# A change to a kernel

A Trainium2 kernel in raw Bass. Each change is traced through the code before it is run; then its result is given, and at the end why.

## The inputs

From the reference program:

~~~python
kernel_name = 'mk_gps_d1_gnn_r32_877eb1'
~~~

The reference program's inputs, by name, type and shape:

~~~text
x: float32 [625, 768]
src: int32 [10625]
dst: int32 [10625]
L0_gnn_W1s: float32 [768, 768]
L0_gnn_b1s: float32 [768]
L0_gnn_W1d: float32 [768, 768]
L0_gnn_b1d: float32 [768]
L0_gnn_attn1: float32 [8, 96]
L0_gnn_ln1_w: float32 [768]
L0_gnn_ln1_b: float32 [768]
L0_gnn_Wos: float32 [768, 768]
L0_gnn_bos: float32 [768]
L0_gnn_Wod: float32 [768, 768]
L0_gnn_bod: float32 [768]
L0_gnn_attno: float32 [1, 768]
L0_gnn_lno_w: float32 [768]
L0_gnn_lno_b: float32 [768]
L0_mix_qkv_w: float32 [2304, 768]
L0_mix_qkv_b: float32 [2304]
L0_mix_proj_w: float32 [768, 768]
L0_mix_proj_b: float32 [768]
L0_mix_proj_mat: float32 [256, 64]
L0_ffn_gate_weight: float32 [8, 768]
L0_ffn_gate_bias: float32 [8]
L0_ffn_w1: float32 [8, 512, 768]
L0_ffn_w2: float32 [8, 768, 512]
L0_ffn_w3: float32 [8, 512, 768]
L0_ffn_sw1: float32 [512, 768]
L0_ffn_sw2: float32 [768, 512]
L0_ffn_sw3: float32 [512, 768]
~~~

## The kernel

This version passes the check below. Parts that the changes do not touch are left out, as marked.

~~~python
from contextlib import ExitStack
import concourse.bass as bass
from concourse import mybir
ACT = mybir.ActivationFunctionType
ALU = mybir.AluOpType
AX = mybir.AxisListType
F32 = mybir.dt.float32
F32R = mybir.dt.float32r
F16 = mybir.dt.float16
I32 = mybir.dt.int32
N = 625
P = 125
T = N // P
D = 768
KC = D // 128
HALF = D // 2
TP = 626
EDGES = 10625
EP = 128
ET = -(-EDGES // EP)
FULL = EDGES // EP
LAST_ROWS = -(-(EDGES - EP * FULL) // 16) * 16 or EP
SPREAD = 12
G = 5
W = 6
# ... lines 26 to 31 stand in the diff
Z_HEADS = 5
DX = D + HEADS1
MH = 12
MD = 64
MF = 256
EXPERTS = 9
ROUTED = EXPERTS - 1
CAP = 128
DE_SLOTS = 8
PROJ_STEPS = 5 + 2 * T
PROJ_FROM = 66
TREE = N // 2
BL = CAP // 128
JOBS_MIN = -(-2 * N // CAP) // 2 * 2
JOBS = -(-((2 * N + ROUTED * (CAP - 1)) // CAP) // 2) * 2
NB = (JOBS + 2) * BL
INTER = 512
IC = INTER // 128
LN_EPS = 1e-5
NEG = -1.0e30
BIG = 1.0e30
PIECE = 1536
def build(nc, x, src, dst, W1s, b1s, W1d, b1d, attn1, ln1_w, ln1_b, Wos, bos, Wod, bod, attno, lno_w,
          lno_b, qkv_wT, qk_bcols, v_brow, proj_wT, proj_b, proj_matT, gate_wT, gate_bias, moe_w, out):
    ctx = ExitStack()
    with ctx:
        def sem(name):
            return ctx.enter_context(nc.semaphore(name))
        def sb(name, shape, dt, stack=ctx):
            return stack.enter_context(nc.sbuf_tensor(name, shape, dt))
        def zone(tensors):
            with ExitStack() as here:
                return [sb(name, shape, dt, here) for name, shape, dt in tensors]
        def dram(name, shape, dt=F32):
            return nc.dram_tensor(name, shape, dt, kind="Internal").ap()
        WL = [DX, D + 1]
        table_src = [dram(f"table_src{l}", (N, WL[l])) for l in range(2)]
        table_dst = [dram(f"table_dst{l}", (N + 1, WL[l])) for l in range(2)]
        HL = [HEADS1, 1]
        dense_logits = [dram(f"dense_logits{l}", (CELLS, HL[l])) for l in range(2)]
        xf_rows = dram("xf_rows", (N, D))
        y_rows = dram("y_rows", (2 * N + 128, D))
        ident = sb("ident", [128, 128], F32)
        iota_i = sb("iota_i", [128, TP], I32)
        iota_h = sb("iota_h", [128, TP], F16)
# ... lines 77 to 92 left out
        den = sb("den", [P, T, HEADS1], F32)
        rden = sb("rden", [P, T, HEADS1], F32)
        mix_rden = sb("mix_rden", [P, T, MH], F32)
        qk_bias = sb("qk_bias", [128, 2 * KC], F32)
        cw = sb("cw", [P, T, EXPERTS], F32)
        gate_s = sb("gate_s", [P, T, 8], F32)
        gate_k = sb("gate_k", [P, T, 8], F32)
        gate_r = sb("gate_r", [P, T, 8], F32)
        gate_t = sb("gate_t", [P, T, 8], F32)
        gate_g = sb("gate_g", [P, T, 4], F32)
        gate_b = sb("gate_b", [P, 8], F32)
        gate_w_raw = sb("gate_w_raw", [128, KC, 8], F32)
        gate_w_hi = sb("gate_w_hi", [128, KC, 8], F32R)
        gate_w_lo = sb("gate_w_lo", [128, KC, 8], F32R)
        ones_row = sb("ones_row", [1, P], F32)
        token_i = sb("token_i", [P, T, 2, 2], I32)
        token_f = sb("token_f", [P, T, 2, 2], F32)
        empty_i = sb("empty_i", [128, 1], I32)
        empty_f = sb("empty_f", [128, 1], F32)
        choice = sb("choice", [P, 3, T, 2], F32)
        block_hot = sb("block_hot", [P, 2 * T, NB], F32)
        empty_row = sb("empty_row", [128, NB], F32)
        place = sb("place", [P, T, 8], F32)
        step_f = sb("step_f", [P, T, 8], F32)
        routed = sb("routed", [P, T, 8], F32)
        numbers = sb("numbers", [P, 128], F32)
        job_count = sb("job_count", [P, 8], F32)
        job_end = sb("job_end", [P, 9], F32)
        job_cmp = sb("job_cmp", [P, JOBS + 1, 8], F32)
        job_expert_f = sb("job_expert_f", [P, JOBS + 1], F32)
        job_expert = sb("job_expert", [P, JOBS + 1], I32)
        jobs_i = sb("jobs_i", [P, 2], I32)
        blocks_f = sb("blocks_f", [P, T, 8], F32)
        list_block = sb("list_block", [P, T, 8], F32)
        before = sb("before", [P, T + 1, 8], F32)
        lower = sb("lower", [P, P], F32)
        ones = sb("ones", [P, P], F32)
        lst = sb("lst", [128, NB, 4], I32)
        gather_i = sb("gather_i", [128, BL], I32)
        scatter_i = sb("scatter_i", [128, BL], I32)
        counts, rows = zone([("counts", [P, T, N], F32), ("rows", [128, 4, D], F32)])
        (hid,) = zone([("hid", [128, 2, IC, TP], F32R)])
# ... lines 135 to 140 stand in the diff
        xt = sb("xt", [128, T * D], F32)
        xt_v = xt[:, 0:KC * N].rearrange("p (k n) -> p k n", k=KC)
        x2 = xt[0:P, :].rearrange("p (t d) -> p t d", t=T)
        (at,) = zone([("at", [128, 2, KC, TP], F32R)])
        mix_qt, mix_kt, mix_v, mix_kp, mix_kv = zone([
            ("mix_qt", [128, 2, N], F32), ("mix_kt", [128, 2, N], F32), ("mix_v", [P, 2, T, 2, MD + 1], F32),
            ("mix_kp", [P, 2, T, MF], F32), ("mix_kv", [128, 2, 2, MD + 1], F32)])
        de, dl_b, dl_a, dl_c, _, dpt1, tree, elu_o_t, elu_m_t = zone([
            ("de", [P, DE_SLOTS, N], F32), ("dl_b", [128, N * 8], F32), ("dl_a", [128, N * 8], F32), ("dl_c", [128, N * 8], F32),
            ("under_raw", [P, 2 * KC * TP + 4 * KC * HALF + 2 * KC * HALF - DE_SLOTS * N - 3 * N * 8], F32), ("dpt", [P, 4 * N], F32),
            ("tree", [P, TREE * 8], F32), ("elu_o", [P, D], F32), ("elu_m", [P, D], F32)])
        dl1_all = (dl_a, dl_b, dl_c)
        dl1 = tuple(v[0:P, :] for v in dl1_all)
        (atg,) = zone([("atg", [128, 2, KC, CAP], F32R)])
        sb("zone_a", [128, 2 * KC * TP], F32)
        wp0, wp1, wraw0, wraw1, fd_stage = zone([
            ("wp0", [128, 2, KC, HALF], F32R), ("wp1", [128, 2, KC, HALF], F32R),
            ("wraw0", [128, KC, HALF], F32), ("wraw1", [128, KC, HALF], F32), ("fd_stage", [P, T, DX], F32)])
        ring_s, ring_d, hot_s, hot_d = zone([
            ("ring_s", [EP, G, DX], F32), ("ring_d", [EP, G, DX], F32),
            ("hot_s", [EP, G, TP], F16), ("hot_d", [EP, G, TP], F16)])
        _, mix_w, pmt, v_row, mix_qp, mix_out = zone([
            ("under_ring", [P, 2 * G * DX], F32), ("mix_w", [128, 2, KC, 3 * 128], F32),
            ("pmt", [128, MF], F32), ("v_row", [1, D], F32), ("mix_qp", [128, 2, 2, N], F32),
            ("mix_out", [P, T, MH, MD + 1], F32)])
        _, wp8, wraw9, wp9 = zone([
            ("under_ring2", [P, 2 * G * DX], F32), ("wp8", [128, 2, KC, HALF], F32R),
            ("wraw9", [128, KC, HALF], F32), ("wp9", [128, 2, KC, HALF], F32R)])
        _, neg = zone([
            ("under_neg", [P, 6 * KC * HALF + T * DX], F32), ("neg", [128, NEG_W], F32)])
        dl2_all, dpt2, elu_o2, elu_m2 = zone([
            ("dl2", [128, T, N], F32), ("dpt2", [P, 4 * N], F32), ("elu_o2", [P, D], F32), ("elu_m2", [P, D], F32)])
        _, gnn, _, xf = zone([
            ("under_gnn", [P, 2 * G * DX], F32), ("gnn", [P, T, D], F32),
            ("under_xf", [P, 6 * 6 * INTER - 2 * G * DX - 2 * T * D], F32), ("xf", [P, T, D], F32)])
        (we,) = zone([("we", [128, 6, 6 * INTER], F32R)])
        _, eraw, silu = zone([("under_we", [128, 6 * 6 * INTER], F32), ("eraw", [128, 3, PIECE], F32),
                              ("silu", [128, 2, TP], F32)])
        (y_in_all,) = zone([("y_in", [128, T, 2, D], F32)])
        dl2, y_in = dl2_all[0:P], y_in_all[0:P]
        raws = [eraw[:, 0, :], eraw[:, 1, :], eraw[:, 2, :], raw3[:, :], raw4[:, :], raw5[:, :]]
        sb("zone_c", [128, 6 * 6 * INTER + 3 * PIECE + 2 * TP - T * D], F32)
        (wraw8,) = zone([("wraw8", [128, KC, HALF], F32)])
        wp, wraw = [wp0, wp1] * 4 + [wp8, wp9], [wraw0, wraw1] * 4 + [wraw8, wraw9]
        b1_all = sb("b1", [128, T, D], F32)
        b1 = b1_all[0:P]
        ps = ctx.enter_context(nc.psum_tensor("ps", [128, 8, 512], F32))
        x_loaded = [sem(f"x_loaded{t}") for t in range(T)]
        idx_loaded, const_ready, pads_ready = sem("idx_loaded"), sem("const_ready"), sem("pads_ready")
        edge_f_ready, edge_tr_full, idx_ready = sem("edge_f_ready"), sem("edge_tr_full"), sem("idx_ready")
        mix_ones = sem("mix_ones")
        small_loaded = sem("small_loaded")
        rows_loaded = {name: sem("rows_" + name) for name in ("gat1", "ln1", "attn2", "gat2s", "gat2d", "ln2", "proj")}
        ln_var, ln_std, ln_done = sem("ln_var"), sem("ln_std"), sem("ln_done")
        tr_full, tr_hi, tr_lo = sem("tr_full"), sem("tr_hi"), sem("tr_lo")
        raw_loaded = [sem(f"raw_loaded{i}") for i in range(2)]
        w_hi, w_lo = sem("w_hi"), sem("w_lo")
        mm_full, mm_used = sem("mm_full"), sem("mm_used")
        src_written = [sem(f"src_written{l}") for l in range(2)]
        dst_written = [sem(f"dst_written{l}") for l in range(2)]
        pool_turn = sem("pool_turn")
        pool_const = sem("pool_const")
        neg_ready, filled = sem("neg_ready"), [sem(f"filled{l}") for l in range(2)]
        gathered = [sem(f"gathered{j}") for j in range(G)]
        ext_ready, att_scaled = sem("ext_ready"), sem("att_scaled")
        z_ready, mul_ready = [sem(f"z_ready{l}") for l in range(2)], [sem(f"mul_ready{l}") for l in range(2)]
        bias_joined, x_biased = sem("bias_joined"), sem("x_biased")
        z_moved, z2_moved = sem("z_moved"), sem("z2_moved")
        edge_done = [sem(f"edge_done{l}") for l in range(2)]
        scattered = [sem(f"scattered{w}") for w in range(W)]
        hot_square, hot_d_ready = sem("hot_square"), sem("hot_d_ready")
        hot_ready, hot_used, counts_ready = sem("hot_ready"), sem("hot_used"), sem("counts_ready")
        dl_loaded = [[sem(f"dl_loaded{l}_{i}") for i in range((3, T)[l])] for l in range(2)]
        max_ready = [sem(f"max_ready{l}") for l in range(2)]
        exp_ready = [sem(f"exp_ready{l}") for l in range(2)]
        probs_ready = [sem(f"probs_ready{l}") for l in range(2)]
        pt_full = [sem(f"pt_full{l}") for l in range(2)]
        pt_copied = [sem(f"pt_copied{l}") for l in range(2)]
        agg_full = [sem(f"agg_full{l}") for l in range(2)]
        elu_min = [sem(f"elu_min{l}") for l in range(2)]
        elu_max = [sem(f"elu_max{l}") for l in range(2)]
        elu_exp = [sem(f"elu_exp{l}") for l in range(2)]
        out_ready = [sem(f"out_ready{l}") for l in range(2)]
        mixc_loaded = sem("mixc_loaded")
        mixw_loaded = [sem(f"mixw_loaded{i}") for i in range(2)]
        mix_full, mix_used = sem("mix_full"), sem("mix_used")
# ... lines 227 to 232 stand in the diff
        dispatch_const, xf_stored = sem("dispatch_const"), sem("xf_stored")
        routed_ready, place_full, place_read = sem("routed_ready"), sem("place_full"), sem("place_read")
        jobs_ready, entries_ready, list_full, list_ready = (sem(n) for n in ("jobs_ready", "entries_ready", "list_full", "list_ready"))
        landed = sem("landed")
        gather_i_ready, scatter_i_ready = sem("gather_i_ready"), sem("scatter_i_ready")
        xg_loaded, ht_full = sem("xg_loaded"), sem("ht_full")
        tg_full, tg_hi, tg_lo, w1_used = sem("tg_full"), sem("tg_hi"), sem("tg_lo"), sem("w1_used")
        y_loaded = [sem(f"y_loaded{t}") for t in range(T)]
        sum_done = sem("sum_done")
        up_hi, up_lo, w2_hi, w2_lo = (sem(n) for n in ("up_hi", "up_lo", "w2_hi", "w2_lo"))
        up_full, silu_done, hid_f, hid_hi, hid_lo = (sem(n) for n in
            ("up_full", "silu_done", "hid_f", "hid_hi", "hid_lo"))
        down_full, down_used = sem("down_full"), sem("down_used")
        out_stored = sem("out_stored")
        step = sem("step")
        astep = sem("astep")
        def pt_psum(u):
            return ps[0:P, 2 * (u % 2):2 * (u % 2) + 2, :].rearrange("p a b -> p (a b)")[:, 512 - 4 * P:512 + P]
        z_ps = ps[:, 7, 0:Z_HEADS * DH1]
        z2_ps = ps[:, 6:8, :].rearrange("p a b -> p (a b)")[:, 0:D]
        def tr_psum(n, t):
            if n == 0:
                b = 2 * ((t + 2) % 4)
            elif n == 1:
                b = 6
            else:
                b = 2 * (t % 2) if n == 3 else 4
            return (ps[:, b:b + 2, :].rearrange("p a b -> p (a b)")[:, 512 - 4 * P:512 + 2 * P]
                    .rearrange("p (k n) -> p k n", k=KC))
        def first(g):
            return isinstance(g, int) and g == 0
        def jobs(eng, start, body, finish):
            start()
            for g in range(2):
                body(g)
            with eng.Fori(1, JOBS_MIN // 2) as m:
                for parity in range(2):
                    body(2 * m + parity)
            eng.wait_ge(jobs_ready, 1)
            count = eng.value_load(jobs_i[0:1, 0:1], min_val=JOBS_MIN, max_val=JOBS)
            with eng.Fori(JOBS_MIN // 2, JOBS // 2) as m:
# ... lines 274 to 287 left out
        cell_rows = [[dense_logits[l][t * P * N:(t * P + 128) * N, :].rearrange("(p s) h -> p (s h)", p=128) for t in range(T)]
# ... lines 289 to 303 left out
        def _(sp):
# ... lines 305 to 330 left out
            def store_table(l, n):
                table, rows_of, written = ((table_src[l], fs, src_written[l]), (table_dst[l], fd_stage, dst_written[l]))[n]
                for t in range(T):
# ... lines 334 to 337 left out
                    if n == 1 and t == 0:
                        sp.dma_start(table[N:N + 1, :], rows_of[0:1, 0, 0:WL[l]]).then_inc(written, 16)
# ... lines 340 to 398 left out
            def store_xf():
                for t in range(T):
                    sp.wait_ge(ln_done, 2 * T + t + 1)
                    for a, b in PARTS:
                        sp.dma_start(xf_rows[t * P + a:t * P + b, :], xf[a:b, t, :]).then_inc(xf_stored, 16)
            sp.wait_ge(mm_used, 50)
            for q in range(6):
# ... lines 406 to 409 left out
                if q >= 4:
                    sp.wait_ge(up_lo, q - 3)
                load_piece(ROUTED, q, q % 4)
            def load_pieces(g, qs):
                at_job = slice(g, g + 1) if isinstance(g, int) else bass.ds(g, 1)
                e = sp.value_load(job_expert[0:1, at_job], min_val=0, max_val=ROUTED)
                for q in qs:
# ... lines 417 to 419 left out
                    elif not first(g):
                        sp.wait_ge(up_lo, 4 * g + q + 1)
                    elif q < 2:
                        sp.wait_ge(w2_lo, q + 1)
                    else:
                        sp.wait_ge(up_lo, q + 1)
# ... lines 426 to 450 left out
        def _(pool):
            pool.memset(ident[:, :], 0.0).then_inc(const_ready, 1)
            pool.wait_ge(const_ready, 1)
            pool.affine_select(out=ident[:, :], in_=ident[:, :], compare_op=ALU.not_equal, fill=1.0, base=0,
                               pattern=[[-1, 128]], channel_multiplier=1).then_inc(const_ready, 1)
            pool.iota(iota_i[:, :], pattern=[[1, TP]], base=0, channel_multiplier=0).then_inc(const_ready, 1)
            pool.memset(eps_ln[:, :], LN_EPS).then_inc(const_ready, 1)
            pool.iota(edge_i[:, 0, :], pattern=[[1, EP]], base=0, channel_multiplier=0)
            pool.iota(edge_i[:, 1, :], pattern=[[0, EP]], base=N, channel_multiplier=0).then_inc(pads_ready, 1)
# ... lines 460 to 463 left out
            pool.iota(empty_i[:, :], pattern=[[0, 1]], base=2 * N + 1, channel_multiplier=1)
# ... lines 465 to 540 left out
        def _(act):
# ... lines 542 to 549 left out
            def transposed_hi(n, t):
                cols = slice(t * P, (t + 1) * P)
                act.wait_ge(tr_full, n * T + t + 1)
                if n == 0:
                    act.copy(xt_v[:, :, cols], tr_psum(n, t))
                act.copy(at[:, 0, :, cols], tr_psum(n, t)).then_inc(tr_hi, 1)
            def weights_hi(qs):
                for q in qs:
# ... lines 558 to 560 left out
                    act.copy(wp[q][:, 0, :, :], wraw[q][:, :, :]).then_inc(w_hi, 1)
# ... lines 562 to 583 left out
            def rows_of_dst(t):
# ... lines 585 to 589 left out
                act.copy(z_ps, ring_d[:, t % G, 0:Z_HEADS * DH1]).then_inc(z_moved, 1)
# ... lines 591 to 596 left out
            for c in range(T):
                act.copy(counts[:, c, 0:512], ps[0:P, c, :])
                b, o = (5, c * 113) if c < 4 else (6, 0)
                last = act.copy(counts[:, c, 512:N], ps[0:P, b, o:o + 113])
            last.then_inc(counts_ready, 1)
            def dense(l):
                H = HL[l]
                pt = dpt1 if l == 0 else dpt2
                def exps(u):
# ... lines 606 to 614 left out
                    act.activation(o, i, ACT.Exp, bias=mxv[:, c, h:h + 1]).then_inc(exp_ready[l], 1)
                def copy_probs(v):
# ... lines 617 to 620 left out
                    act.copy(pt[:, m * N:(m + 1) * N], pt_psum(v)).then_inc(pt_copied[l], 1)
                if l == 1:
# ... lines 623 to 626 left out
                    for c in range(T + 1):
                        if c < T:
# ... lines 629 to 632 left out
                            act.activation(elu_m2[:, :], elu_m2[:, :], ACT.Exp).then_inc(elu_exp[l], 1)
# ... lines 634 to 642 left out
                for u in range(H * T + OUT_LAG + 2):
# ... lines 644 to 652 left out
                    if rest == 0 and 1 <= c <= T:
                        act.wait_ge(elu_min[l], c)
                        act.activation(elu_m_t[:, :], elu_m_t[:, :], ACT.Exp).then_inc(elu_exp[l], 1)
# ... lines 656 to 668 left out
                return act.activation(o, o, ACT.Copy, bias=1e-3)
            for n, (kind, r, h, i) in enumerate(MIX_STEPS):
                act.wait_ge(mix_full, n + 1)
                b, m = mix_bank(n), r % 2
                if (kind, r, h, i) == ("qp", 0, 0, 0):
                    act.wait_ge(dst_written[1], TABLE + 16)
                    act.wait_ge(filled[1], 16)
                if kind in ("q", "k"):
                    which, dstt = (0, mix_qt) if kind == "q" else (1, mix_kt)
                    c0, c1 = MIX_COLS[i]
                    last = act.activation(dstt[:, m, c0:c1], ps[:, b, 0:c1 - c0], ACT.Identity,
                                          bias=qk_bias[:, which * KC + r:which * KC + r + 1])
                elif kind == "v":
                    t0, t1 = (0, 4) if i == 0 else (4, T)
                    last = act.copy(mix_v[:, m, t0:t1, :, 0:MD],
                                    ps[0:P, b, 0:(t1 - t0) * 128].rearrange("p (t h d) -> p t h d", h=2, d=MD))
                elif kind == "kp":
                    t0, t1 = 2 * i, min(2 * i + 2, T)
                    last = features(mix_kp[:, h, t0:t1, :], ps[0:P, b, 0:(t1 - t0) * MF].rearrange("p (t m) -> p t m", m=MF))
                elif kind == "qp":
                    c0, c1 = MIX_COLS[i % 2]
                    last = features(mix_qp[:, h, i // 2, c0:c1], ps[:, b, 0:c1 - c0])
                elif kind == "kv":
                    last = act.copy(mix_kv[:, h, :, :], ps[:, b, 0:2 * (MD + 1)].rearrange("p (m d) -> p m d", m=2))
                else:
                    last = act.copy(mix_out[:, :, 2 * r + h, :], ps[0:P, b, NUM_AT:NUM_AT + T * (MD + 1)].rearrange("p (t d) -> p t d", t=T))
                last.then_inc(mix_used, 1)
                if (kind, r, h) == ("num", KC - 1, 0):
                    weights_hi([8])
            for t in range(T):
                transposed_hi(2, t)
            act.wait_ge(mixo_done, T)
            weights_hi([9])
            act.wait_ge(small_loaded, 48)
            act.copy(gate_w_hi[:, :, :], gate_w_raw[:, :, :]).then_inc(gw_hi, 1)
            def split_hi(g, qs):
                for q in qs:
                    if g is None:
                        act.wait_ge(eraw_loaded[q % 4], 16 * (q // 4 + 1))
                    else:
                        act.wait_ge(eraw_loaded[q], 16 * g + 16 * (3, 3, 2, 2, 1, 1)[q])
                    src = raws[q % 4 if g is None else q]
# ... lines 711 to 722 stand in the diff
            for j in range(IC):
                a = 4 * (j % 2)
                act.wait_ge(up_full, j + 1)
                if j >= 2:
                    act.wait_ge(hid_lo, j - 1)
                act.activation(silu[:, j % 2, 0:314], ps[:, a, 0:314], ACT.Silu)
                act.activation(silu[:, j % 2, 314:TP], ps[:, a + 1, 0:312], ACT.Silu).then_inc(silu_done, 1)
                act.wait_ge(hid_f, j + 1)
                act.copy(hid[:, 0, j, :], silu[:, j % 2, :]).then_inc(hid_hi, 1)
            def tokens_hi(g):
                act.wait_ge(tg_full, g + 1)
                act.copy(atg[:, 0, :, :], tg_psum()).then_inc(tg_hi, 1)
            def hidden_hi(g):
                act.wait_ge(ht_full, g + 1)
                act.wait_ge(down_full, 2 * g + 10)
                act.copy(hid_t[:, 0, :, :], ps[:, HT_BANK, :].rearrange("p (j n) -> p j n", j=IC)).then_inc(hid_hi, 1)
            def start():
                act.wait_ge(up_full, IC)
                split_hi(0, range(4))
                tokens_hi(0)
            def body(g):
                if not first(g):
                    hidden_hi(g - 1)
                act.wait_ge(w1_used, g + 1)
                split_hi(g + 1, (0, 1))
                act.wait_ge(up_full, g + IC + 1)
                act.wait_ge(hid_f, g + IC)
                act.activation(silu[:, 0, 0:INTER], ps[:, 0, :], ACT.Silu).then_inc(silu_done, 1)
                tokens_hi(g + 1)
                split_hi(g + 1, (2, 3))
                act.wait_ge(down_full, 2 * g + 10)
                split_hi(g, (4, 5))
            def finish(last):
                hidden_hi(last)
            jobs(act, start, body, finish)
        @block.vector
        def _(dve):
            ticks = [0]
            def after(ins):
                ticks[0] += 1
                ins.then_inc(step, 1)
# ... lines 764 to 779 left out
            def transposed_lo(n, t):
                cols = slice(t * P, (t + 1) * P)
                dve.wait_ge(tr_hi, n * T + t + 1)
                dve.tensor_tensor(at[:, 1, :, cols], tr_psum(n, t), at[:, 0, :, cols].bitcast(F32), ALU.subtract).then_inc(tr_lo, 1)
# ... lines 784 to 835 left out
            dve.scalar_tensor_tensor(out=cell_i[:, :], in0=dst_f[:, :], scalar=float(N), in1=src_f[:, :],
# ... lines 837 to 962 left out
            def dense(l):
# ... lines 964 to 978 left out
                def joined(c):
                    w = TREE * 8 // 8
                    after(dve.tensor_copy(tree[:, w:w + 8], dl1[c % 3][:, 2 * TREE * 8:N * 8]))
# ... lines 982 to 1052 left out
            def second():
                dve.wait_ge(mm_used, 50)
                dve.memset(at[:, :, :, N:TP].bitcast(F32), 0.0)
# ... lines 1056 to 1058 left out
                for c in range(T + 1):
# ... lines 1060 to 1068 left out
                                                       op0=ALU.subtract, op1=ALU.mult))
                        after(dve.scalar_tensor_tensor(out=x2[:, c - 1, :], in0=o, scalar=rstd[:, c - 1:c], in1=x2[:, c - 1, :],
                                                       op0=ALU.mult, op1=ALU.add))
                        ln_stats(c - 1, x2[:, c - 1, :])
                    if c >= 3:
                        transposed_lo(3, c - 3)
                    if c < T:
                        dve.wait_ge(elu_exp[1], c + 1)
                        dve.wait_ge(elu_max[1], c + 1)
                        dve.scalar_tensor_tensor(out=gnn[:, c, :], in0=elu_m2[:, :], scalar=-1.0, in1=elu_o2[:, :],
                                                 op0=ALU.add, op1=ALU.add).then_inc(out_ready[1], 1)
                        dve.wait_ge(out_ready[1], c + 1)
                        ln_stats(c, gnn[:, c, :])
                    if c >= 1:
                        ln_rstd(3, c - 1)
                        normalise(c - 1, x2[:, c - 1, :], xf[:, c - 1, :]).then_inc(ln_done, 1)
            dve.wait_ge(counts_ready, 1)
            dense(0)
            for t in range(2, T):
                transposed_lo(1, t)
            weights_lo([5])
            dve.wait_ge(rows_loaded["attn2"], 16)
            products_out(4, fs, 3, "gat2s", attention=True)
            weights_lo([6])
            products_out(5, fs, 3, "gat2s", attention=True)
            weights_lo([7])
            products_out(6, fd_stage, 1, "gat2d", attention=True)
            products_out(7, fd_stage, 1, "gat2d", attention=True)
            dve.memset(mix_v[:, :, :, :, MD:MD + 1], 1.0).then_inc(mix_ones, 1)
            edges_second()
            dve.wait_ge(rows_loaded["ln2"], 32)
            dve.wait_ge(gw_hi, 1)
            dve.tensor_tensor(gate_w_lo[:, :, :], gate_w_raw[:, :, :], gate_w_hi[:, :, :].bitcast(F32), ALU.subtract).then_inc(gw_lo, 1)
            dense(1)
            def split_lo(g, qs):
                for q in qs:
                    if q < 4:
                        dve.wait_ge(up_hi, q + 1 if g is None else 4 * g + q + 5)
                    else:
                        dve.wait_ge(w2_hi, q - 3 if g is None else 2 * g + q - 1)
                    src = raws[q % 4 if g is None else q]
                    m, h = q // 2, q % 2
                    part = slice(h * PIECE, (h + 1) * PIECE)
                    dve.tensor_tensor(we[:, 2 * m + 1, part], src, we[:, 2 * m, part].bitcast(F32),
                                      ALU.subtract).then_inc(up_lo if q < 4 else w2_lo, 1)
            split_lo(None, (0, 1))
            transposed_lo(3, 3)
            transposed_lo(3, 4)
            split_lo(None, (2, 3))
            def cmp(o, a, b, op):
                after(dve.tensor_tensor(o, a, b, op))
            dve.wait_ge(gate_exp, 1)
            after(dve.tensor_scalar(gate_s[:, :, :], gate_s[:, :, :], 1.0, None, ALU.add))
            after(dve.reciprocal(gate_s[:, :, :], gate_s[:, :, :]))
            after(dve.tensor_tensor(gate_k[:, :, :], gate_s[:, :, :], gate_b[:, :].unsqueeze(1).to_broadcast([P, T, 8]), ALU.add))
            pairs = gate_k[:, :, :].rearrange("p t (g e) -> p t g e", e=2)
            after(dve.tensor_tensor(gate_g[:, :, :], pairs[:, :, :, 0], pairs[:, :, :, 1], ALU.add))
            def ranks(score, n):
                after(dve.memset(gate_r[:, :, 0:n], 0.0))
                for i in range(n):
                    o = score[:, :, i:i + 1]
                    if i > 0:
                        dve.tensor_tensor(gate_t[:, :, 0:i], o.to_broadcast([P, T, i]), score[:, :, 0:i], ALU.is_gt)
                    if i + 1 < n:
                        dve.tensor_tensor(gate_t[:, :, i + 1:n], o.to_broadcast([P, T, n - i - 1]), score[:, :, i + 1:n], ALU.is_ge)
                    after(dve.memset(gate_t[:, :, i:i + 1], 0.0))
                    after(dve.tensor_tensor(gate_r[:, :, 0:n], gate_r[:, :, 0:n], gate_t[:, :, 0:n], ALU.add))
            ranks(gate_g, 4)
            after(dve.tensor_scalar(gate_t[:, :, 0:4], gate_r[:, :, 0:4], 2.0, -BIG, ALU.is_ge, ALU.mult))
            gt2 = gate_t[:, :, 0:4].unsqueeze(3).to_broadcast([P, T, 4, 2])
            after(dve.tensor_tensor(pairs, pairs, gt2, ALU.add))
            ranks(gate_k, 8)
            after(dve.tensor_scalar(gate_t[:, :, :], gate_r[:, :, :], 2.0, None, ALU.is_lt))
            after(dve.tensor_tensor(gate_s[:, :, :], gate_s[:, :, :], gate_t[:, :, :], ALU.mult))
            after(dve.tensor_reduce(gate_g[:, :, 0:1].rearrange("p t a -> p (t a)"), gate_s[:, :, :], AX.X, ALU.add))
            after(dve.tensor_scalar(gate_g[:, :, 0:1], gate_g[:, :, 0:1], 1e-6, None, ALU.add))
            after(dve.reciprocal(gate_g[:, :, 0:1], gate_g[:, :, 0:1]))
            after(dve.tensor_tensor(cw[:, :, 0:8], gate_s[:, :, :], gate_g[:, :, 0:1].to_broadcast([P, T, 8]), ALU.mult))
            dve.tensor_scalar(routed[:, :, :], gate_r[:, :, :], 2.0, None, ALU.is_lt).then_inc(routed_ready, 1)
            def entry(j, values, o):
                after(dve.tensor_scalar(step_f[:, :, :], gate_r[:, :, :], float(j), None, ALU.is_equal))
                after(dve.tensor_tensor(step_f[:, :, :], step_f[:, :, :], values, ALU.mult))
                after(dve.tensor_reduce(o, step_f[:, :, :], AX.X, ALU.add))
            for j in range(2):
                entry(j, cw[:, :, 0:8], choice[:, 2, :, j])
            after(dve.memset(before[:, 0, :], 0.0))
            def places():
                dve.wait_ge(place_full, 1)
                dve.tensor_copy(place[:, :, :], ps[0:P, 3, 320:360].rearrange("p (t e) -> p t e", t=T))
                dve.tensor_copy(step_f[:, :, :], ps[0:P, 3, 360:400].rearrange("p (t e) -> p t e", t=T)).then_inc(place_read, 1)
                dve.wait_ge(place_read, 1)
                for t in range(T):
                    after(dve.tensor_tensor(before[:, t + 1, :], before[:, t, :], step_f[:, t, :], ALU.add))
                after(dve.tensor_scalar(job_count[:, :], before[:, T, :], 0.0, None, ALU.is_gt))
                for m in range(CAP, N, CAP):
# ... lines 1164 to 1177 left out
                for m in range(256, N, 128):
# ... lines 1179 to 1204 left out
            split_lo(None, (4, 5))
            for j in range(IC):
# ... lines 1207 to 1209 left out
                dve.tensor_tensor(silu[:, j % 2, 314:TP], silu[:, j % 2, 314:TP], ps[:, a + 1, 0:312], ALU.mult).then_inc(hid_f, 1)
# ... lines 1211 to 1217 left out
            for u in range(10):
                if u in (0, 4):
                    split_lo(0, (0, 1) if u == 0 else (2, 3))
# ... lines 1221 to 1240 left out
            def body(g):
                if not first(g):
                    hidden_lo(g - 1)
                split_lo(g + 1, (0, 1))
# ... lines 1245 to 1249 left out
                split_lo(g + 1, (2, 3))
                if not first(g):
                    weighted(g - 1)
                split_lo(g, (4, 5))
# ... lines 1254 to 1264 left out
        def _(pe):
            def mm3(o, lt, r, start, stop):
                pe.matmul(o, lt(0), r(0), start=start, stop=False)
                pe.matmul(o, lt(0), r(1), start=False, stop=False)
                return pe.matmul(o, lt(1), r(0), start=False, stop=stop)
            def transposes(n, t, src):
                if n == 2:
                    pe.wait_ge(mixo_done, t + 1)
                else:
                    pe.wait_ge(ln_done, (n - (n == 3)) * T + t + 1)
                back = (4, 1, 1, 2)[n]
                if t >= back:
                    pe.wait_ge(tr_lo, n * T + t - back + 1)
                elif n == 1:
                    pe.wait_ge(elu_min[0], 4)
                elif n == 3:
                    pe.wait_ge(pt_copied[1], T)
                for k in range(KC):
                    last = pe.transpose(tr_psum(n, t)[:, k, :], src[:, t, k * 128:(k + 1) * 128], ident[0:P, 0:P])
                last.then_inc(tr_full, 1)
            def products(q, n, tiles=range(T)):
                pe.wait_ge(w_lo, q + 1)
                for t in tiles:
                    pe.wait_ge(tr_lo, n * T + t + 1)
# ... lines 1289 to 1291 left out
                    for k in range(KC):
                        last = mm3(ps[0:P, u % 4, 0:HALF],
                                   lambda s: at[:, s, k, t * P:(t + 1) * P],
# ... lines 1295 to 1299 left out
            pe.wait_ge(tr_lo, 4)
            products(0, 0)
            pe.wait_ge(edge_f_ready, 1)
            pe.wait_ge(tr_lo, T)
            for n in range(2):
                last = pe.transpose(ps[:, 4 + n, 0:ET], edge_f[:, n, :], ident[0:ET, 0:ET])
# ... lines 1306 to 1310 left out
            cbanks = [(c, 0, 0, 512) for c in range(T)] + [(5 if c < 4 else 6, c * 113 if c < 4 else 0, 512, N) for c in range(T)]
# ... lines 1312 to 1321 left out
            def dense(l):
# ... lines 1323 to 1325 left out
                for u in range(H * T + AGG_LAG):
                    if u < H * T:
# ... lines 1328 to 1332 left out
                        for s in range(T):
                            last = pe.transpose(pt_psum(u)[:, s * P:(s + 1) * P], e[:, s * P:(s + 1) * P], ident[0:P, 0:P])
# ... lines 1335 to 1338 left out
                    if v >= 0:
# ... lines 1340 to 1344 left out
                        for part in range(1 if H > 1 else 2):
# ... lines 1346 to 1348 left out
                            for s in range(T):
                                last = pe.matmul(o, pt[:, m * N + s * P:m * N + (s + 1) * P], fs[:, s, col:col + w],
                                                 start=s == 0, stop=s == T - 1)
                        last.then_inc(agg_full[l], 1)
                        if l == 1 and c >= 2:
                            transposes(3, c - 2, xf)
# ... lines 1355 to 1377 left out
                        pe.wait_ge(mixw_loaded[m], 48 * (r // 2 + 1))
                    s = 0 if kind == "q" else 1
                    c0, c1 = MIX_COLS[i]
                    for k in range(KC):
                        last = pe.matmul(ps[:, b, 0:c1 - c0], mix_w[:, 1 - m, k, s * 128:(s + 1) * 128], xt_v[:, k, c0:c1],
                                         start=k == 0, stop=k == KC - 1)
                elif kind == "v":
                    for x_, t in enumerate(range(4) if i == 0 else range(4, T)):
                        o = ps[0:P, b, x_ * 128:(x_ + 1) * 128]
                        pe.matmul(o, ones_row[:, :], v_row[:, r * 128:(r + 1) * 128], start=True, stop=False)
                        for k in range(KC):
                            last = pe.matmul(o, xt_v[:, k, t * P:(t + 1) * P], mix_w[:, 1 - m, k, 256:384], start=False, stop=k == KC - 1)
                elif kind == "kp":
                    emptied("k", r, 0)
                    for t in range(2 * i, min(2 * i + 2, T)):
                        last = pe.matmul(ps[0:P, b, (t % 2) * MF:(t % 2 + 1) * MF], mix_kt[hp, m, t * P:(t + 1) * P],
                                         pmt[hp, :], start=True, stop=True)
                elif kind == "qp":
                    emptied("q", r, 0)
                    c0, c1 = MIX_COLS[i % 2]
                    last = pe.matmul(ps[:, b, 0:c1 - c0], pmt[hp, (i // 2) * 128:(i // 2 + 1) * 128], mix_qt[hp, m, c0:c1],
                                     start=True, stop=True)
                elif kind == "kv":
                    emptied("v", r, 0)
                    emptied("kp", r, h)
                    for f in range(2):
                        for t in range(T):
                            last = pe.matmul(ps[:, b, f * (MD + 1):(f + 1) * (MD + 1)], mix_kp[:, h, t, f * 128:(f + 1) * 128],
                                             mix_v[:, m, t, h, :], start=t == 0, stop=t == T - 1)
                else:
                    emptied("qp", r, h)
                    emptied("kv", r, h)
                    for t in range(T):
                        for f in range(2):
                            last = pe.matmul(ps[0:P, b, NUM_AT + t * (MD + 1):NUM_AT + (t + 1) * (MD + 1)], mix_qp[:, h, f, t * P:(t + 1) * P],
                                             mix_kv[:, h, f, :], start=f == 0, stop=f == 1)
                last.then_inc(mix_full, 1)
            transposes(2, 0, b1)
            for t in range(T):
                if t + 1 < T:
                    transposes(2, t + 1, b1)
                products(8, 2, (t,))
# ... lines 1420 to 1448 stand in the diff
                            pe.wait_ge(place_read, 1)
                        for k in range(KC):
                            last = mm3(ps[:, bank, 0:b_ - a], lambda s: w13[m][s][:, k, j * 128:(j + 1) * 128],
                                       lambda s: at[:, s, k, a:b_], k == 0, k == KC - 1)
                last.then_inc(up_full, 1)
                if j == 1:
                    pe.wait_ge(hid_f, 1)
                    pe.wait_ge(dispatch_const, 2)
                    pe.wait_ge(routed_ready, 1)
                    rt = routed[:, :, :].rearrange("p t e -> p (t e)")
                    pe.matmul(ps[0:P, 3, 320:360], lower[:, :], rt, start=True, stop=True)
                    pe.matmul(ps[0:P, 3, 360:400], ones[:, :], rt, start=True, stop=True).then_inc(place_full, 1)
            pe.wait_ge(w2_lo, 2)
            pe.wait_ge(hid_f, IC - 1)
            pe.wait_ge(entries_ready, 1)
            for n in range(2 * T):
                last = pe.matmul(ps[:, 3, 400:400 + 3 * NB], slot_hot[:, n, :], entries[:, n, :, :].rearrange("p b c -> p (b c)"),
                                 start=n == 0, stop=n == 2 * T - 1)
            last.then_inc(list_full, 1)
            for us in (range(4), range(4, 8), range(8, 10)):
                for k in range(IC):
                    if us[0] == 0:
                        pe.wait_ge(hid_lo, k + 1)
                    for u in us:
                        t, h = u // 2, u % 2
                        if u == 3 and k == 0:
                            pe.wait_ge(list_ready, 1)
                        if u >= 8 and k == 0:
                            pe.wait_ge(down_used, down_bank(u) + 1)
                        last = mm3(ps[0:P, down_bank(u), 0:HALF], lambda s: hid[:, s, k, t * P:(t + 1) * P],
                                   lambda s: w2v[s][:, k, h * HALF:(h + 1) * HALF], k == 0, k == IC - 1)
                        if k == IC - 1:
                            last.then_inc(down_full, 1)
            def transpose_tokens(g):
                pe.wait_ge(xg_loaded, 16 * g + 16)
                if not first(g):
                    pe.wait_ge(tg_lo, g)
                for k in range(KC):
                    last = pe.transpose(tg_psum()[:, k, :], xg[:, k * 128:(k + 1) * 128], ident[:, :])
                last.then_inc(tg_full, 1)
            def up(m):
                for k in range(KC):
                    last = mm3(ps[:, m, :], lambda s: atg[:, s, k, :], lambda s: w13[m][s][:, k, :], k == 0, k == KC - 1)
                return last
            def transpose_hidden(g):
                pe.wait_ge(hid_f, g + IC + 1)
                for j in range(IC):
                    last = pe.transpose(ps[:, HT_BANK, j * 128:(j + 1) * 128], hid_rows[:, j * 128:(j + 1) * 128], ident[:, :])
                last.then_inc(ht_full, 1)
            def down(g):
# ... lines 1499 to 1501 left out
                for h in range(2):
                    for k in range(IC):
                        last = mm3(ps[:, DOWN_BANKS[h], 0:HALF], lambda s: hid_t[:, s, k, :],
# ... lines 1505 to 1509 left out
            def body(g):
                pe.wait_ge(up_lo, 4 * g + 6)
# ... lines 1512 to 1516 left out
                pe.wait_ge(up_lo, 4 * g + 8)
# ... lines 1518 to 1535 left out
MIX_STEPS = mixer_steps()
MIX_COLS = ((0, 313), (313, N))
# ... lines 1538 to 1540 left out
def mix_bank(n):
    kind, _, h, _ = MIX_STEPS[n]
# ... lines 1543 to 1548 left out
def lay_out(inputs):
# ... lines 1550 to 1563 left out
    def pieces(w, chunks):
        e, o, i = w.shape
        t = w.transpose(0, 2, 1).reshape(e, 2, chunks // 2, 128, o)
        return t.transpose(0, 1, 3, 2, 4).reshape(e, 2, 128, PIECE)
# ... lines 1568 to 1571 left out
def kernel(**inputs):
# ... lines 1573 to 1583 left out
    args['out'] = nc.dram_tensor("out_0_dram", (N, D), _mybir.dt.from_np(_np.dtype('float32')), kind="ExternalOutput").ap()
# ... lines 1585 to 1587 left out
~~~

## The check

Each version is built for the chip and then run in the instruction-level simulator with its race detector on. The run must end, and the outputs must be finite and agree with the reference within bounds. A version can fail by a data race, a semaphore race, a deadlock, NaN or inf, wrong values, a read of memory that it has not written, or a refusal by the build. The simulator fills memory that was never written with NaN and refuses most reads of bytes that still belong to an earlier tile. The race detector takes semaphore waits and drains, with what follows from them, as order. Queue order serves between TensorE's matmuls and transposes, except in the row-tile case below; on another engine it does not order a compute instruction's write after an earlier compute instruction's read, whatever the distance. It also counts as data races, when nothing orders them, two engines on one PSUM bank and 32-partition quadrant, reads included; two matmuls from different row tiles of one tiling mode into one bank and quadrant; and two Pool instructions in which different Q7 cores both read or both write the same 16 partitions, the cores being counted from each operand's start partition. A wait on an engine's compute instruction covers its earlier compute instructions. Most reads of SBUF or PSUM bytes last written under another tensor's name are refused, padding included.

## Change 1, to the kernel above

~~~diff
--- before.py
+++ after.py
@@ -26,6 +26,7 @@
 CELLS = 128 * 3072
 NEG_W = 1024
 PARTS = ((0, 112), (112, 125))
+GATE_COLS = ((0, 2 * P), (2 * P, N + 1))
 ROW_PARTS = (((0, 128),),) * 4 + (PARTS,)
 HEADS1 = 8
 DH1 = D // HEADS1
@@ -135,6 +136,7 @@
         hid_t, hid_rows, raw4, raw5, y_sb = zone([("hid_t", [128, 2, IC, CAP], F32R), ("hid_rows", [128, INTER], F32),
                                                    ("raw4", [128, PIECE], F32), ("raw5", [128, PIECE], F32), ("y_sb", [128, D], F32)])
         sb("zone_d", [128, T * N + 4 * D], F32)
+        _, gate_rows = zone([("under_gate", [128, PIECE], F32), ("gate_rows", [8, TP], F32)])
         raw3, xg = zone([("raw3", [128, PIECE], F32), ("xg", [128, D], F32)])
         _, slot_hot, entries = zone([("under_hot", [128, PIECE], F32), ("slot_hot", [P, 2 * T, 128], F32), ("entries", [P, 2 * T, NB, 3], F32)])
         fs = sb("fs", [P, T, DX], F32)
@@ -227,6 +229,7 @@
         mixr_done = sem("mixr_done")
         mixo_done = sem("mixo_done")
         xagain_loaded = sem("xagain_loaded")
+        gate_part, gate_moved = sem("gate_part"), sem("gate_moved")
         gate_full, gate_exp, gate_done = sem("gate_full"), sem("gate_exp"), sem("gate_done")
         gw_hi, gw_lo = sem("gw_hi"), sem("gw_lo")
         eraw_loaded = [sem(f"eraw_loaded{i}") for i in range(6)]
@@ -711,12 +714,16 @@
                     m, h = q // 2, q % 2
                     act.copy(we[:, 2 * m, h * PIECE:(h + 1) * PIECE], src).then_inc(up_hi if q < 4 else w2_hi, 1)
             dense(1)
+            act.wait_ge(gate_part, 1)
+            act.copy(gate_rows[:, 0:2 * P], ps[0:8, 6, 0:2 * P]).then_inc(gate_moved, 1)
             split_hi(None, (0, 1))
             transposed_hi(3, 3)
             transposed_hi(3, 4)
             split_hi(None, (2, 3))
+            act.wait_ge(gate_part, 2)
+            act.copy(gate_rows[:, 2 * P:TP], ps[0:8, 7, 0:3 * P + 1]).then_inc(gate_moved, 1)
             act.wait_ge(gate_full, 1)
-            act.activation(gate_s[:, :, :], ps[0:P, 7, 0:T * 8].rearrange("p (t e) -> p t e", t=T), ACT.Exp,
+            act.activation(gate_s[:, :, :], ps[0:P, 7, 384:384 + T * 8].rearrange("p (t e) -> p t e", t=T), ACT.Exp,
                            scale=-1.0).then_inc(gate_exp, 1)
             act.wait_ge(xf_stored, 16 * len(PARTS) * T)
             split_hi(None, (4, 5))
@@ -1420,29 +1427,36 @@
             products(9, 2)
             pe.wait_ge(mm_used, 50)
             dense(1)
-            def gate_product(t):
-                pe.wait_ge(tr_lo, 3 * T + t + 1)
+            def gate_product(n):
+                a, b_ = GATE_COLS[n]
+                pe.wait_ge(tr_lo, 3 * T + (2, T)[n])
                 for k in range(KC):
-                    last = mm3(ps[0:P, 7, t * 8:(t + 1) * 8], lambda s: at[:, s, k, t * P:(t + 1) * P],
-                               lambda s: (gate_w_hi, gate_w_lo)[s][:, k, :], k == 0, k == KC - 1)
-                return last
-            transposes(3, 3, xf)
+                    last = mm3(ps[0:8, 6 + n, 0:b_ - a], lambda s: (gate_w_hi, gate_w_lo)[s][:, k, :],
+                               lambda s: at[:, s, k, a:b_], k == 0, k == KC - 1)
+                last.then_inc(gate_part, 1)
+            def gate_columns():
+                for t in range(T):
+                    pe.wait_ge(gate_moved, 1 if t < 2 else 2)
+                    last = pe.transpose(ps[0:P, 7, 384 + t * 8:392 + t * 8], gate_rows[:, t * P:(t + 1) * P], ident[0:8, 0:8])
+                last.then_inc(gate_full, 1)
             pe.wait_ge(gw_lo, 1)
             pe.wait_ge(elu_max[1], 4)
-            for t in range(3):
-                gate_product(t)
+            gate_product(0)
+            transposes(3, 3, xf)
             transposes(3, 4, xf)
-            gate_product(3)
-            gate_product(4).then_inc(gate_full, 1)
+            gate_product(1)
             w13 = [[we[:, 2 * m + s, :].rearrange("p (k i) -> p k i", i=INTER) for s in range(2)] for m in range(2)]
             w2v = [we[:, 4 + s, :].rearrange("p (k d) -> p k d", d=D) for s in range(2)]
-            pe.wait_ge(up_lo, 4)
             for j in range(IC):
                 if j == 1:
                     pe.wait_ge(gate_exp, 1)
                 if j >= 2:
                     pe.wait_ge(hid_f, j - 1)
                 for m in range(2):
+                    if j == 0:
+                        pe.wait_ge(up_lo, 2 * m + 2)
+                        if m == 1:
+                            gate_columns()
                     for n, (a, b_) in enumerate(((0, 314), (314, TP))):
                         bank = 4 * (j % 2) + 2 * m + n
                         if j == 2 and bank == 3:
~~~

### Trace

1. The diff, in order.
- `GATE_COLS = ((0, 250), (250, 626))`.
- A zone holds `under_gate` [128, 1536] and `gate_rows` [8, 626], fp32, at the base shared by `raw3`/`xg`, `slot_hot`/`entries` and `fs`.
- New semaphores are `gate_part` and `gate_moved`.
- ACT copies `ps[0:8, 6, 0:250]` and later `ps[0:8, 7, 0:376]` into `gate_rows`, and the exp now reads bank 7 at columns 384:424.
- PE swaps the operands in `gate_product`, uses banks 6 and 7, and adds `gate_columns`. The first gate product moves ahead of `transposes(3, 3, xf)`.
- `pe.wait_ge(up_lo, 4)` becomes waits for 2 and then 4 inside j = 0.

2. Shapes of the products. The stationary operand `gate_w_hi[:, k, :]` is 128 x 8 float32r, and the moving operand is `at[:, s, k, 0:250]` or `[..., 250:626]`. The outputs are 8 x 250 and 8 x 376 fp32, which take 1000 and 1504 bytes, each inside one 2 KiB bank. Column 625 of `at` belongs to no token. `dve.memset(at[:, :, :, N:TP].bitcast(F32), 0.0)` writes it in `second()`, ahead of the `transposed_lo(3, ...)` increments that PE awaits. Both operands are in SBUF and the output is in PSUM, so the forms are legal.

3. Does `gate_rows` cover live bytes? It takes floats 1536 to 2161 from the base. `raw3` ends at 1536. `fs` has 776 floats per t, so `gate_rows` cuts into t = 1 and t = 2, which `dense(1)` reads as moving operands. ACT writes after `gate_part` 1, which PE raises after its last `dense(1)` matmul, so those reads are covered. `xg` and `slot_hot` also lie there. Their first writes are in omitted lines. The printed consumer chain puts routing placement behind `place_full`, issued at j = 1 after `gate_columns`. `entries` starts at float 2816, clear of the range.

4. Are all bytes of `gate_rows` written before they are read? Columns 0:250 come from the first copy, 250:626 from the second. Transposes t = 0 and 1 read 0:250 after `gate_moved` 1. t = 2 to 4 read 250:625 after `gate_moved` 2. Reads and names match the writes.

5. Does the order hang? `gate_product(0)` waits for `tr_lo` 15 + 2 = 17. PE issues `transposes(3, c - 2, xf)` for t = 0, 1, 2 within `dense(1)`, and DVE's `second()` runs `transposed_lo(3, c - 3)` for c = 3, 4, 5, giving 16, 17, 18. So 17 is reachable with no later PE work. ACT then gets `gate_part` 1, copies, runs `split_hi(None, (0, 1))`, and reaches `transposed_hi(3, 3)`. PE's `transposes(3, 3)` needs `tr_lo` 17 and `transposes(3, 4)` needs 18. DVE finishes `split_lo(None, (0, 1))` and the two transposes, so `tr_lo` reaches 20 and `gate_product(1)` goes. ACT raises `up_hi` to 4 before waiting for `gate_part` 2, and DVE raises `up_lo` to 4 from that. PE's wait of 4 and both `gate_moved` values are reachable. No cycle appears.

6. Bank 6 is newly used by the gate. `pe.wait_ge(elu_max[1], 4)` still precedes it. The exact aggregation banks are left out, as is the engine of each elu read. Bank 7 relied on that same wait, and a 768-column result spans two banks. Nothing printed shows a reader of bank 6 outside it. ACT's copy of bank 6 precedes its `gate_exp`, which PE awaits before j = 1 writes banks 4 to 7.

7. The split `up_lo` wait: j = 0, m = 0 reads `w13[0]`, written by pieces 0 and 1 (`up_lo` 2), and writes banks 0 and 1. `tr_psum(3, 4)` used banks 0 and 1, and its readers are covered by `tr_lo` 20 in `gate_product(1)`. Then m = 1 waits for `up_lo` 4 and, before its own matmuls into banks 2 and 3, calls `gate_columns()`. This part is covered.

8. What does `gate_columns` write, and what orders it? For t = 0 the wait is `pe.wait_ge(gate_moved, 1 if t < 2 else 2)`, so value 1. The output is `ps[0:P, 7, 384:392]`: bank 7, all four quadrants. For t = 1 it is columns 392:400 with the same wait. ACT's second copy reads `ps[0:8, 7, 0:3 * P + 1]`, bank 7, quadrant 0, and gives `gate_moved` 2 only on completing. Is that read ordered before the t = 0 transpose?

9. PE has waited for `gate_moved` 1 (ACT's bank 6 copy), `tr_lo` 20 (whose ACT predecessor is `transposed_hi(3, 4)`) and `up_lo` 4. The last follows `up_hi` 4, from ACT's final `split_hi(None, (2, 3))` copy. All of these sit before the bank 7 copy in ACT's program:
   - `split_hi(None, (2, 3))` gives `up_hi` 4;
   - `act.wait_ge(gate_part, 2)`;
   - the copy of bank 7.

   In the other direction, ACT's `gate_part` 2 covers only `gate_product(1)`, issued before j = 0. The copy may therefore run while PE issues transposes t = 0 and 1. DVE's split of piece 3 gives the copy time, but no semaphore value that PE awaits before transposes t = 0 and 1 follows from the copy.

10. Do disjoint columns (0:376 against 384:400) help? The Trainium skill's PSUM page says a TensorE write and a ScalarE read on one bank and quadrant collide even at disjoint columns, and asks for guards by bank and quadrant. The check counts the same pair as a data race. From t = 2 the wait of 2 covers the copy, but t = 0 and t = 1 are already exposed. Their source data come from bank 6, while their destination is bank 7.

11. The remaining place: ACT's exp waits for `gate_full`, after t = 4, and j = 1 waits for `gate_exp`, so the columns 384:424 are guarded on the reading side.

12. Weighing: shapes, bytes, overlays and progress hold on the printed lines. The one fault is the unordered pair on bank 7, quadrant 0: the ACT copy to `gate_rows[:, 2 * P:TP]` against the PE transposes for t = 0 and 1. The missing order exists on every schedule, since no wait links them. The forecast is that the race detector reports a PSUM bank conflict, even where values would come out right.

Verdict before the run: it fails with a data race (chance of passing: 6 in 100).

### Result

The version failed with a data race.

~~~text
PsumBankConflict: PSUM bank conflict (core 0): PE WRITE(ps) and the earlier Activation READ(ps) both use PSUM bank 7, partitions 0-31, and nothing orders them: the earlier instruction is Activation instruction #659 and engine PE is only synchronized with Activation instructions through #658.
Prior Instruction I-4127 : ACT TensorCopy wait:S[gate_part]>=2 out=[dt.float32@gate_rows_set+250:[[626, 8], [1, 376]]] in=[dt.float32@ps_set+3584:[[4096, 8], [1, 376]]]  update:S[gate_moved]++1
Current Instruction I-11538 :  PE Matmult wait:S[gate_moved]>=1 out=[dt.float32@ps_set+3968:[[4096, 125], [1, 8]]] in=[dt.float32@ident_set:[[128, 8], [1, 8]], dt.float32@gate_rows_set:[[626, 8], [1, 125]]] start_tensor_calc=True stop_tensor_calc=True is_transpose=True tile_size=(32, 128) tile_position=(0, 0) 
~~~

## Trying a fix

Steps 8 to 10 found this: Activation #659 is the `gate_part` 2 copy reading bank 7, while the PE transpose with `gate_moved`>=1 knows Activation only through #658. Every transpose writes bank 7, so t = 0 and 1 must also await `gate_moved` 2.

~~~diff
--- before.py
+++ after.py
@@ -1437,5 +1437,5 @@
             def gate_columns():
                 for t in range(T):
-                    pe.wait_ge(gate_moved, 1 if t < 2 else 2)
+                    pe.wait_ge(gate_moved, 2)
                     last = pe.transpose(ps[0:P, 7, 384 + t * 8:392 + t * 8], gate_rows[:, t * P:(t + 1) * P], ident[0:8, 0:8])
                 last.then_inc(gate_full, 1)
~~~

The second copy raises `gate_moved` to 2, so its bank 7 read now precedes all five transposes. ACT needs only `gate_part` 2, issued before j = 0, and earlier splits, so no wait cycle arises. No count or space changes. The remaining risk is a hidden fault in later first writes over `gate_rows` by `xg` or `slot_hot`; those lines are left out, but likely follow `place_full`. A pass is expected. Chance of passing: 88 in 100.

The patched version passed the check.

The pass confirms that awaiting the bank 7 copy ends the conflict, and that no fault hid behind it in the simulator; the patched version was not run on a chip. It cures the fault, giving up the chance for the t = 0 and t = 1 transposes to overlap that copy. "ACT needs only `gate_part` 2 … and earlier splits" omits `act.wait_ge(tr_full, n * T + t + 1)` in `transposed_hi`, whose transposes also precede j = 0. The remark on `xg` and `slot_hot` guessed at left-out lines.

## Why change 1 failed

The check's rule decides the case: two engines on one PSUM bank and 32-partition quadrant need an order, reads included. Before the change ACT's one gate read of bank 7 was the exp, behind `gate_full`, and PE's `pe.wait_ge(gate_exp, 1)` at j = 1 ordered its next writes there.

By the Trainium skill's PSUM page, a TensorE write overlapping a ScalarE read there raises `PSUM_COLLISION` and can spoil the read. A chip is harmed if the two overlap in time; not run.

The trace in hindsight. The forecast was right, by the real cause. Steps 8 and 9 decided it, and step 10 rightly set aside the disjoint columns. Steps 3 and 6 rested partly on left-out lines, for the first writes of `xg` and `slot_hot` and for the aggregation banks. The patched version keeps that `gate_rows` placement and that bank 6 use, and its pass settles both doubts for the simulator. It also bears out the finding of step 5 that the waits form no cycle, with `gate_moved` 2 now awaited from the first transpose.

To carry over. When a change makes one engine write a PSUM bank and quadrant that another still reads, check that an awaited semaphore value follows from the read of that very bank, whether the read raises it or a later instruction ordered after the read does. A value that follows only from the read of the bank from which the data came is not enough, and separate columns in a shared quadrant do not help.
